# Pool start-up memsets, the sweep line index and the closing wait in a two-phase attention and four-direction convolution kernel in raw Bass

A Trainium2 kernel in raw Bass, reviewed for correctness before it was run.

## The reference

~~~python
import numpy as np
import jax
import jax.numpy as jnp
def _softmax(x, axis=-1):
    return jax.nn.softmax(x, axis=axis)
def _gelu(x):
    return jax.nn.gelu(x, approximate=True)
def _silu(x):
    return jax.nn.silu(x)
def _sigmoid(x):
    return jax.nn.sigmoid(x)
def _layernorm(x, axis=-1, eps=1e-5):
    m = jnp.mean(x, axis=axis, keepdims=True)
    v = jnp.var(x, axis=axis, keepdims=True)
    return (x - m) / jnp.sqrt(v + eps)
def _scatter_add(tgt, idx, src, axis=0):
    return tgt.at[idx].add(src)
def _segment_sum(src, seg, n):
    return jax.ops.segment_sum(src, seg, n)
kernel_name = 'mk_conv_preact_d2_conv_nchw128_c6f1c3'
def setup_inputs(seed: int = 0):
    np.random.seed(seed)
    _w = jnp.asarray
    def _rec_inputs():
        import jax
        import jax.numpy as jnp
        _gk = jax.random.key(seed)
        x = -0.0005212 + 1 * jax.random.normal(jax.random.fold_in(_gk, 1), (104, 128, 16, 16), jnp.float32)
        return x
    x = _rec_inputs()
    def _L0_conv_setup():
        import jax, jax.numpy as jnp
        import numpy as np
        import math
        C = 128
        N_HEAD = 4
        T = 26
        def _neighbors():
            angles = [(0, 90), (0, -90)]
            for i in range(1, 4):
                angles += [(0 + 45 * j, -90 + 45 * i) for j in range(8)]
            angles = np.array(angles)
            d = np.abs(angles.reshape(26, 1, 2) - angles.reshape(1, 26, 2))
            d = np.sum(np.minimum(d, 360 - d), axis=2)
            ab = d == 45
            ab[0, -8::2] = True
            ab[-8::2, 0] = True
            ab[1, 2:10:2] = True
            ab[2:10:2, 1] = True
            sel = [np.argwhere(ab[i]).reshape(-1) for i in range(26)]
            K = max((len(s) for s in sel))
            idx = np.zeros((26, K), np.int32)
            msk = np.zeros((26, K), bool)
            for i, s in enumerate(sel):
                idx[i, :len(s)] = s
                msk[i, :len(s)] = True
            return (jnp.asarray(idx), jnp.asarray(msk))
        key = jax.random.key(seed)
        ks = jax.random.split(key, 5)
        B_total = 4 * T
        x = jax.random.normal(ks[0], (B_total, C, 16, 16), dtype=jnp.float32)
        s = 1.0 / math.sqrt(C)
        w_in = jax.random.uniform(ks[1], (3 * C, C), minval=-s, maxval=s, dtype=jnp.float32)
        b_in = jnp.zeros((3 * C,), jnp.float32)
        w_out = jax.random.uniform(ks[2], (C, C), minval=-s, maxval=s, dtype=jnp.float32)
        b_out = jnp.zeros((C,), jnp.float32)
        return {'x': x, 'w_in': w_in, 'b_in': b_in, 'w_out': w_out, 'b_out': b_out}
    _L0_conv_all = _L0_conv_setup()
    _L0_conv_in = {k: v for k, v in _L0_conv_all.items() if k in ('w_in', 'b_in', 'w_out', 'b_out', )}
    del _L0_conv_all
    def _L1_conv_setup():
        import jax, jax.numpy as jnp
        import numpy as np
        K = 9
        PAD = K // 2
        def _conv1d(x, w):
            return jax.lax.conv_general_dilated(x, w, window_strides=(1,), padding=((PAD, PAD),), dimension_numbers=('NCH', 'OIH', 'NCH'))
        def _propagate(x, w, axis, reverse):
            xm = jnp.moveaxis(x, axis, 0)
            if reverse:
                xm = xm[::-1]
            def step(prev, cur):
                new = cur + jax.nn.relu(_conv1d(prev, w))
                return (new, new)
            _, outs = jax.lax.scan(step, xm[0], xm[1:])
            res = jnp.concatenate([xm[:1], outs], axis=0)
            if reverse:
                res = res[::-1]
            return jnp.moveaxis(res, 0, axis)
        key = jax.random.key(seed)
        ks = jax.random.split(key, 5)
        B, C, H, W = (16, 128, 72, 200)
        scale = 1.0 / np.sqrt(C * K)
        x = jax.random.normal(ks[0], (B, C, H, W), dtype=jnp.float32)
        w_down = jax.random.normal(ks[1], (C, C, K), dtype=jnp.float32) * scale
        w_up = jax.random.normal(ks[2], (C, C, K), dtype=jnp.float32) * scale
        w_right = jax.random.normal(ks[3], (C, C, K), dtype=jnp.float32) * scale
        w_left = jax.random.normal(ks[4], (C, C, K), dtype=jnp.float32) * scale
        return {'x': x, 'w_down': w_down, 'w_up': w_up, 'w_right': w_right, 'w_left': w_left}
    _L1_conv_all = _L1_conv_setup()
    _L1_conv_in = {k: v for k, v in _L1_conv_all.items() if k in ('w_down', 'w_up', 'w_right', 'w_left', )}
    del _L1_conv_all
    return {
        "x": x,
        "L0_conv_w_in": _L0_conv_in["w_in"],
        "L0_conv_b_in": _L0_conv_in["b_in"],
        "L0_conv_w_out": _L0_conv_in["w_out"],
        "L0_conv_b_out": _L0_conv_in["b_out"],
        "L1_conv_w_down": _L1_conv_in["w_down"],
        "L1_conv_w_up": _L1_conv_in["w_up"],
        "L1_conv_w_right": _L1_conv_in["w_right"],
        "L1_conv_w_left": _L1_conv_in["w_left"],
    }
def reference(x, L0_conv_w_in, L0_conv_b_in, L0_conv_w_out, L0_conv_b_out, L1_conv_w_down, L1_conv_w_up, L1_conv_w_right, L1_conv_w_left):
    import jax
    import jax.numpy as jnp
    def _L0_conv_ref(x, w_in, b_in, w_out, b_out):
        import jax, jax.numpy as jnp
        import numpy as np
        import math
        C = 128
        N_HEAD = 4
        T = 26
        def _neighbors():
            angles = [(0, 90), (0, -90)]
            for i in range(1, 4):
                angles += [(0 + 45 * j, -90 + 45 * i) for j in range(8)]
            angles = np.array(angles)
            d = np.abs(angles.reshape(26, 1, 2) - angles.reshape(1, 26, 2))
            d = np.sum(np.minimum(d, 360 - d), axis=2)
            ab = d == 45
            ab[0, -8::2] = True
            ab[-8::2, 0] = True
            ab[1, 2:10:2] = True
            ab[2:10:2, 1] = True
            sel = [np.argwhere(ab[i]).reshape(-1) for i in range(26)]
            K = max((len(s) for s in sel))
            idx = np.zeros((26, K), np.int32)
            msk = np.zeros((26, K), bool)
            for i, s in enumerate(sel):
                idx[i, :len(s)] = s
                msk[i, :len(s)] = True
            return (jnp.asarray(idx), jnp.asarray(msk))
        bt, c, h, w = x.shape
        B = bt // T
        L = h * w
        H = N_HEAD
        dh = c // H
        idx, msk = _neighbors()
        Kn = idx.shape[1]
        xt = x.reshape(B, T, c, L).transpose(0, 1, 3, 2)
        wq, wk, wv = jnp.split(w_in, 3, axis=0)
        bq, bk, bv = jnp.split(b_in, 3, axis=0)
        q = xt @ wq.T + bq
        kv = xt[:, idx].reshape(B, T, Kn * L, c)
        k = kv @ wk.T + bk
        v = kv @ wv.T + bv
        qh = q.reshape(B, T, L, H, dh)
        kh = k.reshape(B, T, Kn * L, H, dh)
        vh = v.reshape(B, T, Kn * L, H, dh)
        scores = jnp.einsum('btqhd,btkhd->bthqk', qh, kh) / math.sqrt(dh)
        key_bias = jnp.where(jnp.repeat(msk, L, axis=1), 0.0, -1000000000.0)
        scores = scores + key_bias[None, :, None, None, :]
        attn = jax.nn.softmax(scores, axis=-1)
        out = jnp.einsum('bthqk,btkhd->btqhd', attn, vh).reshape(B, T, L, c)
        out = out @ w_out.T + b_out
        return out.transpose(0, 1, 3, 2).reshape(bt, c, h, w)
    def _L1_conv_ref(x, w_down, w_up, w_right, w_left):
        import jax, jax.numpy as jnp
        import numpy as np
        K = 9
        PAD = K // 2
        def _conv1d(x, w):
            return jax.lax.conv_general_dilated(x, w, window_strides=(1,), padding=((PAD, PAD),), dimension_numbers=('NCH', 'OIH', 'NCH'))
        def _propagate(x, w, axis, reverse):
            xm = jnp.moveaxis(x, axis, 0)
            if reverse:
                xm = xm[::-1]
            def step(prev, cur):
                new = cur + jax.nn.relu(_conv1d(prev, w))
                return (new, new)
            _, outs = jax.lax.scan(step, xm[0], xm[1:])
            res = jnp.concatenate([xm[:1], outs], axis=0)
            if reverse:
                res = res[::-1]
            return jnp.moveaxis(res, 0, axis)
        x = _propagate(x, w_down, 2, False)
        x = _propagate(x, w_up, 2, True)
        x = _propagate(x, w_right, 3, False)
        x = _propagate(x, w_left, 3, True)
        return x
    def _gn(v, G=32, eps=1e-5):
        B_, C_, H_, W_ = v.shape
        g = v.reshape(B_, G, C_ // G, H_, W_)
        m = jnp.mean(g, axis=(2, 3, 4), keepdims=True)
        s = jnp.var(g, axis=(2, 3, 4), keepdims=True)
        return ((g - m) / jnp.sqrt(s + eps)).reshape(v.shape)
    def _ln_c(v, eps=1e-6):
        m = jnp.mean(v, axis=1, keepdims=True)
        s = jnp.var(v, axis=1, keepdims=True)
        return (v - m) / jnp.sqrt(s + eps)
    def _ln_t(v, eps=1e-5):
        m = jnp.mean(v, axis=-1, keepdims=True)
        s = jnp.var(v, axis=-1, keepdims=True)
        return (v - m) / jnp.sqrt(s + eps)
    def _to_tokens(v):
        B_, C_, H_, W_ = v.shape
        return v.reshape(B_, C_, H_ * W_).transpose(0, 2, 1)
    def _from_tokens(t, like):
        B_, C_, H_, W_ = like.shape
        return t.transpose(0, 2, 1).reshape(B_, C_, H_, W_)
    x = x + _L0_conv_ref(_gn(x), L0_conv_w_in, L0_conv_b_in, L0_conv_w_out, L0_conv_b_out)
    x = x + _L1_conv_ref(_gn(x), L1_conv_w_down, L1_conv_w_up, L1_conv_w_right, L1_conv_w_left)
    return x
_drawn_inputs = setup_inputs
def setup_inputs(seed=0):
    import zlib
    import numpy as np
    out = dict(_drawn_inputs(seed))
    spreads = {'L0_conv_b_in': (0.0, 0.36), 'L0_conv_b_out': (0.0, 0.454)}
    factors = {'L0_conv_w_in': 8.0}
    for name, (base, spread) in spreads.items():
        noise = np.random.default_rng([zlib.crc32(name.encode()), seed]).standard_normal(out[name].shape)
        drawn = base * np.exp(spread * noise) if base else spread * noise
        out[name] = jnp.asarray(drawn.astype(out[name].dtype))
    for name, factor in factors.items():
        out[name] = (out[name] * factor).astype(out[name].dtype)
    return out
~~~

## The kernel before

This version failed with a data race:

~~~text
RaceCondition: Serialization hazard (Pool instruction with Q7 core 6 writing SBUF partitions 96-111 then Pool instruction with Q7 core 0 writing SBUF partitions 96-111): the earlier instruction is Pool instruction #5 and engine Pool is only synchronized with Pool instructions through #4 when the current instruction issues; two Q7 cores both reading, or both writing, the same 16 SBUF partitions at the same time can corrupt data and hang the Pool engine (seen on trn2 hardware). Make the Pool engine wait for the earlier instruction's completion before it issues the current one.
Earlier instruction:
I-724 :  PL Memset out=[dt.float32@ones_set:[[32, 128], [1, 32]]] mode=Const constant=1065353216  update:S[constants_set]++1
Current instruction:
I-725 :  PL Memset out=[dt.float32@kstack_set+2555904:[[26624, 2], [1, 26624]]] mode=Const constant=1065353216  update:S[constants_set]++1
~~~

~~~python
from contextlib import ExitStack
import numpy as np
import concourse.bass as bass
from concourse import mybir
F32 = mybir.dt.float32
F32R = mybir.dt.float32r
ACT = mybir.ActivationFunctionType
ALU = mybir.AluOpType
AX = mybir.AxisListType
IMAGES, C, SIDE = 104, 128, 16
L = SIDE * SIDE
T = 26
B = IMAGES // T
HEADS = 4
DH = C // HEADS
SCALE = float(DH) ** -0.5
GROUP = C // 32
TAPS = 9
STEPS = SIDE - 1
QT = L // 128
UNITS = HEADS * QT
PARTS = 3 * DH
ROWS = PARTS + 2
W_Q, W_K, W_V, W_O, AVG, IDENT, BIAS = 0, 128, 256, 384, 512, 640, 768
B_Q, B_K, B_V, B_O = BIAS, BIAS + 1, BIAS + 2, BIAS + 3
SMALL = BIAS + 4
def neighbours():
    angles = [(0, 90), (0, -90)]
    for i in range(1, 4):
        angles += [(45 * j, -90 + 45 * i) for j in range(8)]
    angles = np.array(angles)
    d = np.abs(angles.reshape(T, 1, 2) - angles.reshape(1, T, 2))
    d = np.sum(np.minimum(d, 360 - d), axis=2)
    near = d == 45
    near[0, -8::2] = True
    near[-8::2, 0] = True
    near[1, 2:10:2] = True
    near[2:10:2, 1] = True
    return [[int(j) for j in np.argwhere(near[i]).reshape(-1)] for i in range(T)]
NEAR = neighbours()
UNIT0 = [2 * sum(len(n) for n in NEAR[:t]) for t in range(T + 1)]
ALL_UNITS = UNIT0[T]
PAIRS = ALL_UNITS // 2
FIRST_SLOT, END_SLOT = 8 * (0 - 3) - 4, 8 * (T + 1) + 1
SHARED = {}
for _s in range(FIRST_SLOT, END_SLOT):
    for _kind, _off in (("q", 8 * 3 - 2), ("max", 8 - 5), ("out", -8 - 7)):
        _t, _r = divmod(_s + _off, 8)
        if _r == 0 and 0 <= _t < T:
            SHARED[_kind, _t] = len(SHARED)
SHARED_USES = len(SHARED)
X_RING, Q_RING, P_RING, S_RING = 7, 4, 4, 2
KGROUP = 4
KGROUPS = [min(KGROUP, T - g) for g in range(0, T, KGROUP)]
KG = len(KGROUPS)
KPAIRS = T // 2
def ring_total(n, ring, k):
    return (n - k + ring - 1) // ring
def build(nc, x, small, w_sweep, out):
    y_dram = nc.dram_tensor("y_after_attention", (IMAGES, C, L), F32, kind="Internal").ap()
    x_b = x.rearrange("(b t) c l -> b c t l", t=T)
    y_b = y_dram.rearrange("(b t) c l -> b c t l", t=T)
    x_all = x.rearrange("i c l -> c i l")
    y_all = y_dram.rearrange("i c l -> c i l")
    out_all = out.rearrange("i c l -> c i l")
    ctx = ExitStack()
    attention = ExitStack()
    with ctx:
        def sem(name):
            return ctx.enter_context(nc.semaphore(name))
        def sb(stack, name, shape, dt=F32):
            return stack.enter_context(nc.sbuf_tensor(name, shape, dt))
        cst = sb(ctx, "cst", [128, SMALL])
        stats = sb(ctx, "stats", [128, IMAGES, 6])
        work = sb(ctx, "work", [128, 5, IMAGES])
        norm = sb(ctx, "norm", [128, 2, IMAGES])
        out_bias = sb(ctx, "out_bias", [128, 1])
        ones = sb(ctx, "ones", [128, DH])
        kstack = sb(attention, "kstack", [128, T, HEADS, L], F32R)
        v = sb(attention, "v", [128, T, QT, C])
        probs = sb(attention, "probs", [128, P_RING, HEADS * L])
        sums = sb(attention, "sums", [128, S_RING, HEADS * L])
        qstack = sb(attention, "qstack", [128, Q_RING, HEADS, L], F32R)
        g_pair = sb(attention, "g_pair", [128, 2, 2 * L])
        x_t = sb(attention, "x_t", [128, X_RING, L])
        g_q = sb(attention, "g_q", [128, 2, L])
        q_hi = sb(attention, "q_hi", [128, 2, L], F32R)
        q_lo = sb(attention, "q_lo", [128, 2, L], F32R)
        row_max = sb(attention, "row_max", [128, 2, UNITS, 2])
        neg_max = sb(attention, "neg_max", [128, UNITS])
        max_parts = sb(attention, "max_parts", [128, 2, 2 * UNITS], F32R)
        max_rows = sb(attention, "max_rows", [2 * UNITS, 2, 128], F32R)
        recip = sb(attention, "recip", [128, L])
        attn = sb(attention, "attn", [128, 2, L])
        y_t = sb(attention, "y_t", [128, 2, L])
        norm_b = sb(attention, "norm_b", [128, 2, T])
        stats_b = sb(attention, "stats_b", [128, T, 6])
        k_hi = [probs[:, 2 * i, :].bitcast(F32R) for i in range(2)]
        k_lo = [probs[:, 2 * i + 1, :].bitcast(F32R) for i in range(2)]
        attention.close()
        PI = 2 * T
        xs = [sb(ctx, f"xs{p}", [128, PI, SIDE, SIDE]) for p in range(2)]
        w_raw = sb(ctx, "w_raw", [128, 2, TAPS * C])
        w_hi = sb(ctx, "w_hi", [128, 4, TAPS * C], F32R)
        w_lo = sb(ctx, "w_lo", [128, 4, TAPS * C], F32R)
        row_hi = sb(ctx, "row_hi", [128, 2, SIDE * T], F32R)
        row_lo = sb(ctx, "row_lo", [128, 2, SIDE * T], F32R)
        y_back = sb(ctx, "y_back", [128, 2, 4 * L])
        ps_t = [ctx.enter_context(nc.psum_tensor(f"ps_t{i}", [128, 512], F32)) for i in range(3)]
        ps_m = [ctx.enter_context(nc.psum_tensor(f"ps_m{i}", [128, 512], F32)) for i in range(2)]
        ps_o = [ctx.enter_context(nc.psum_tensor(f"ps_o{i}", [128, 512], F32)) for i in range(2)]
        ps_x = ctx.enter_context(nc.psum_tensor("ps_x", [128, 512], F32))
        s_small = sem("small_loaded")
        s_const = sem("constants_set")
        s_pre = [sem(f"prepass_x_loaded{i}") for i in range(P_RING)]
        s_read = sem("prepass_x_read")
        s_link = sem("dve_step")
        s_mean = sem("channel_means_made")
        s_var = sem("channel_variances_made")
        s_veps = sem("group_variance_plus_eps_made")
        s_ob = sem("value_bias_projected")
        s_ob2 = sem("output_bias_made")
        s_avg = sem("group_average_made")
        s_rt = sem("square_root_made")
        s_start = sem("sample_may_start")
        s_normb = sem("norm_of_sample_ready")
        s_xk = [sem(f"key_x_loaded{i}") for i in range(2)]
        s_g = sem("key_g_made")
        s_kp = sem("keys_and_values_projected")
        s_khi = sem("key_hi_made")
        s_klo = sem("key_lo_made")
        s_v = sem("values_copied")
        s_ks = [sem(f"keys_stacked{i}") for i in range(2)]
        s_xt = [sem(f"x_t_loaded{i}") for i in range(X_RING)]
        s_gq = sem("query_g_made")
        s_qp = sem("query_projected")
        s_qhi = sem("query_hi_made")
        s_qlo = sem("query_lo_made")
        s_qs = [sem(f"query_stacked{i}") for i in range(Q_RING)]
        s_ms = [sem(f"row_scores_made{i}") for i in range(2)]
        s_mr = [sem(f"row_max_made{i}") for i in range(2)]
        s_neg = sem("negative_max_made")
        s_mhi = sem("max_hi_made")
        s_mp = sem("max_parts_made")
        s_mt = sem("max_transposed")
        s_mc = sem("max_rows_copied")
        s_mk = [sem(f"max_stacked{i}") for i in range(2)]
        s_t = sem("scores_made")
        s_e = sem("exp_made")
        s_pv = sem("values_product_made")
        s_ps = sem("pair_summed")
        s_d = sem("row_sums_made")
        s_rc = sem("row_sums_inverted")
        s_n = sem("attention_divided")
        s_op = sem("output_projected")
        s_y = sem("y_made")
        s_st = sem("y_stats_made")
        s_ys = [sem(f"y_stored{i}") for i in range(2)]
        s_w = [sem(f"sweep_w_loaded{i}") for i in range(2)]
        s_wsp = sem("sweep_w_split")
        s_whi = sem("sweep_w_hi_made")
        s_yl = [sem(f"first_pair_y_loaded{i}") for i in range(2 * T // 4)]
        s_yl2 = sem("second_pair_y_loaded")
        s_xn = [sem(f"pair_normalised{i}") for i in range(2)]
        s_cv = [sem(f"conv_made{i}") for i in range(2)]
        s_new = [sem(f"new_row_made{i}") for i in range(2)]
        s_hi = [sem(f"row_hi_made{i}") for i in range(2)]
        s_lo = [sem(f"row_lo_made{i}") for i in range(2)]
        s_yb = [sem(f"y_reloaded{i}") for i in range(2)]
        s_yp = sem("pair_b_y_reloaded")
        s_fa = sem("first_pair_added")
        s_fb = sem("second_pair_added")
        s_out = sem("out_stored")
        PRE = IMAGES // 4
        PG = PI // 4
        PER_KS = [12 * 16 * ring_total(KG, 2, i) for i in range(2)]
        FINAL_SPLITS = 62
        block = ctx.enter_context(nc.Block())
        def stack_keys(queue, k, n, h, parts):
            for part in parts:
                src = (k_hi, k_lo, k_hi)[part][k % 2]
                queue.dma_start(
                    kstack[DH * part:DH * part + DH, KGROUP * k:KGROUP * k + n, h, :].bitcast(F32),
                    src[DH * h:DH * h + DH, 0:n * L].bitcast(F32).rearrange("c (i l) -> c i l", l=L)
                ).then_inc(s_ks[k % 2], 16)
        def store(queue, pair, k, added):
            queue.wait_ge(added, k + 1)
            queue.dma_start(out_all[:, pair * PI + 4 * k:pair * PI + 4 * k + 4, :],
                            xs[pair][:, 4 * k:4 * k + 4, :, :].rearrange("c i h w -> c i (h w)")
                            ).then_inc(s_out, 16)
        def parts_of(row, c):
            return row[:, c, :].rearrange("c (p i) -> c p i", i=T)
        def place(d, j):
            return j if d % 2 == 0 else STEPS - j
        def line(xp, c, d, at):
            one = xp[:, c * T:c * T + T, bass.ds(at, 1), :] if d < 2 else xp[:, c * T:c * T + T, :, bass.ds(at, 1)]
            return one.rearrange("c i a w -> c (a w) i") if d < 2 else one.rearrange("c i h a -> c (h a) i")
        @block.sync
        def _(sp):
            sp.dma_start(cst[:, :], small).then_inc(s_small, 16)
            for n in range(PRE):
                if n >= P_RING:
                    sp.wait_ge(s_read, n - P_RING + 1)
                sp.dma_start(probs[:, n % P_RING, :].rearrange("c (i l) -> c i l", l=L),
                             x_all[:, 4 * n:4 * n + 4, :]).then_inc(s_pre[n % P_RING], 16)
            with sp.Fori(0, B) as b:
                sp.wait_ge(s_start, b + 1)
                xb = x_b[b]
                def load_keys_x(k):
                    n = KGROUPS[k]
                    sp.dma_start(sums[:, k % 2, 0:n * L].rearrange("c (i l) -> c i l", l=L),
                                 xb[:, KGROUP * k:KGROUP * k + n, :]).then_inc(s_xk[k % 2], 16)
                load_keys_x(0)
                load_keys_x(1)
                for k in range(KG):
                    last_pair = (KGROUP * k + KGROUPS[k]) // 2
                    if k + 2 < KG:
                        sp.wait_ge(s_g, b * KPAIRS + last_pair)
                        load_keys_x(k + 2)
                    sp.wait_ge(s_klo, b * KPAIRS + last_pair)
                    n = KGROUPS[k]
                    for h in range(2):
                        stack_keys(sp, k, n, h, (0, 1, 2))
                for s in range(FIRST_SLOT, END_SLOT):
                    t, r = divmod(s + 24 - 3, 8)
                    if r == 0 and 0 <= t < T:
                        sp.wait_ge(s_qlo, b * T + t + 1)
                        for h in range(HEADS):
                            for part, src in enumerate((q_hi, q_hi, q_lo)):
                                sp.dma_start(qstack[DH * part:DH * part + DH, t % Q_RING, h, :].bitcast(F32),
                                             src[DH * h:DH * h + DH, t % 2, :].bitcast(F32)
                                             ).then_inc(s_qs[t % Q_RING], 16)
            sp.wait_ge(s_start, B + 1)
            for i in range(2):
                sp.wait_ge(s_ys[i], 16 * B * ring_total(T, 2, i))
            for d in range(2):
                sp.dma_start(w_raw[:, d, :], w_sweep[:, d, :]).then_inc(s_w[d], 16)
            for k in range(PG):
                sp.dma_start(xs[0][:, 4 * k:4 * k + 4, :, :].rearrange("c i h w -> c i (h w)"),
                             y_all[:, 4 * k:4 * k + 4, :]).then_inc(s_yl[k], 16)
            for d in range(2, 4):
                sp.wait_ge(s_wsp, d - 1)
                sp.dma_start(w_raw[:, d - 2, :], w_sweep[:, d, :]).then_inc(s_w[d - 2], 16)
            for k in range(PG):
                sp.dma_start(xs[1][:, 4 * k:4 * k + 4, :, :].rearrange("c i h w -> c i (h w)"),
                             y_all[:, PI + 4 * k:PI + 4 * k + 4, :]).then_inc(s_yl2, 16)
            for k in range(PG):
                if k >= 2:
                    sp.wait_ge(s_fa, k - 1)
                sp.dma_start(y_back[:, k % 2, :].rearrange("c (i l) -> c i l", l=L),
                             y_all[:, 4 * k:4 * k + 4, :]).then_inc(s_yb[k % 2], 16)
                if k >= 1:
                    store(sp, 0, k - 1, s_fa)
            store(sp, 0, PG - 1, s_fa)
            sp.wait_ge(s_out, 16 * PG)
            sp.dma_start(xs[0][:, :, :, :].rearrange("c i h w -> c i (h w)"),
                         y_all[:, PI:2 * PI, :]).then_inc(s_yp, 16)
            for k in range(PG):
                store(sp, 1, k, s_fb)
            sp.wait_ge(s_out, 16 * 2 * PG)
        @block.gpsimd
        def _(pool):
            pool.memset(ones[:, :], 1.0).then_inc(s_const, 1)
            pool.memset(kstack[PARTS:ROWS, :, :, :].bitcast(F32), 1.0).then_inc(s_const, 1)
            with pool.Fori(0, B) as b:
                for p in range(PAIRS):
                    pool.wait_ge(s_e, b * 2 * ALL_UNITS + 4 * p + 4)
                    if p >= S_RING:
                        pool.wait_ge(s_d, b * PAIRS + p - S_RING + 1)
                    nc.gpsimd.tensor_tensor(sums[:, p % S_RING, :], probs[:, 2 * p % P_RING, :],
                                            probs[:, (2 * p + 1) % P_RING, :], ALU.add).then_inc(s_ps, 1)
            pool.wait_ge(s_start, B + 2)
            pool.wait_ge(s_yl2, 16 * PG)
            for i in range(PI):
                last = nc.gpsimd.tensor_scalar(xs[1][:, i, :, :], xs[1][:, i, :, :],
                                               norm[:, 0, PI + i:PI + i + 1], norm[:, 1, PI + i:PI + i + 1],
                                               ALU.mult, ALU.add)
            last.then_inc(s_xn[1], 1)
            for c in range(2):
                pool.wait_ge(s_lo[c], FINAL_SPLITS)
            for k in range(PG):
                pool.wait_ge(s_yb[k % 2], 16 * (k // 2 + 1))
                part = xs[0][:, 4 * k:4 * k + 4, :, :].rearrange("c i h w -> c (i h w)")
                nc.gpsimd.tensor_tensor(part, part, y_back[:, k % 2, :], ALU.add).then_inc(s_fa, 1)
        @block.scalar
        def _(act):
            act.wait_ge(s_small, 16)
            act.wait_ge(s_veps, 1)
            nc.scalar.activation(work[:, 3, :], work[:, 2, :], ACT.Sqrt).then_inc(s_rt, 1)
            with act.Fori(0, B) as b:
                act.wait_ge(s_start, b + 1)
                xb = x_b[b]
                for p in range(KPAIRS):
                    k, j = divmod(p, 2)
                    act.wait_ge(s_kp, b * 2 * KPAIRS + 2 * p + 1)
                    if k >= 2 and j == 0:
                        act.wait_ge(s_ks[k % 2], b * PER_KS[k % 2] + 12 * 16 * (k // 2))
                    nc.scalar.activation(k_hi[k % 2][:, 512 * j:512 * j + 512], ps_t[p % 2][:, :], ACT.Identity,
                                         bias=cst[:, B_K:B_K + 1]).then_inc(s_khi, 1)
                    act.wait_ge(s_kp, b * 2 * KPAIRS + 2 * p + 2)
                    nc.scalar.activation(v[:, 2 * p:2 * p + 2, :, :].rearrange("p i k c -> p (i k c)"),
                                         ps_m[p % 2][:, :], ACT.Copy).then_inc(s_v, 1)
                    if j == 1 or p == KPAIRS - 1:
                        act.wait_ge(s_klo, b * KPAIRS + p + 1)
                        for h in range(2, HEADS):
                            stack_keys(act, k, KGROUPS[k], h, (0, 1, 2))
                for s in range(FIRST_SLOT, END_SLOT):
                    t, r = divmod(s + 24 + 4, 8)
                    if r == 0 and 0 <= t < T:
                        if t >= X_RING:
                            act.wait_ge(s_y, b * T + t - X_RING + 1)
                        act.dma_start(x_t[:, t % X_RING, :], xb[:, t, :]).then_inc(s_xt[t % X_RING], 16)
                    t, u = divmod(s, 8)
                    if 0 <= t < T and u < 2 * len(NEAR[t]):
                        n = UNIT0[t] + u
                        for half in range(2):
                            act.wait_ge(s_t, b * 2 * ALL_UNITS + 2 * n + half + 1)
                            if half == 0 and n >= P_RING:
                                act.wait_ge(s_pv, b * ALL_UNITS + n - P_RING + 1)
                                act.wait_ge(s_ps, b * PAIRS + (n - P_RING) // 2 + 1)
                            nc.scalar.activation(probs[:, n % P_RING, 512 * half:512 * half + 512],
                                                 ps_t[(2 * n + half) % 3][:, :], ACT.Exp,
                                                 scale=SCALE).then_inc(s_e, 1)
                    t, r = divmod(s + 24 - 2, 8)
                    if r == 0 and 0 <= t < T:
                        act.wait_ge(s_qp, b * T + t + 1)
                        if t >= 2:
                            act.wait_ge(s_qs[(t - 2) % Q_RING], b * 192 * ring_total(T, Q_RING, (t - 2) % Q_RING)
                                        + 192 * ((t - 2) // Q_RING + 1))
                        nc.scalar.activation(q_hi[:, t % 2, :], ps_x[:, 0:L], ACT.Identity,
                                             bias=cst[:, B_Q:B_Q + 1]).then_inc(s_qhi, 1)
                    t, r = divmod(s + 8 - 6, 8)
                    if r == 0 and 0 <= t < T:
                        act.wait_ge(s_mc, b * T + t + 1)
                        for part in range(2):
                            act.dma_start(
                                qstack[PARTS + part:PARTS + part + 1, t % Q_RING, :, :].bitcast(F32)
                                .rearrange("p h (k l) -> p (h k) l", l=128),
                                max_rows[UNITS * part:UNITS * part + UNITS, t % 2, :].bitcast(F32)
                            ).then_inc(s_mk[t % 2], 16)
                    t, r = divmod(s - 16 - 1, 8)
                    if (r == 0 and 0 <= t < T) or s == END_SLOT - 1:
                        t = min(t, T - 1) if r == 0 else T - 1
                        act.wait_ge(s_y, b * T + t + 1)
                        act.dma_start(y_b[b][:, t, :], y_t[:, t % 2, :]).then_inc(s_ys[t % 2], 16)
            act.wait_ge(s_veps, 2)
            nc.scalar.activation(work[:, 3, :], work[:, 2, :], ACT.Sqrt).then_inc(s_rt, 1)
            for pair in range(2):
                done, splits = 4 * STEPS * pair, FINAL_SPLITS * pair
                for d in range(4):
                    if d % 2 == 0:
                        if d == 0:
                            act.wait_ge(s_xn[pair], 1)
                        for c in range(2):
                            if splits:
                                act.wait_ge(s_lo[c], splits)
                            nc.scalar.activation(parts_of(row_hi, c), line(xs[pair], c, d, 0),
                                                 ACT.Copy).then_inc(s_hi[c], 1)
                        splits += 1
                    with act.Fori(1, STEPS + 1) as j:
                        for c in range(2):
                            act.wait_ge(s_new[c], j + done)
                            nc.scalar.activation(parts_of(row_hi, c), line(xs[pair], c, d, place(d, j)),
                                                 ACT.Copy).then_inc(s_hi[c], 1)
                    done += STEPS
                    splits += STEPS
        @block.vector
        def _(dve):
            vec = nc.vector
            links = [0]
            def link(ins):
                links[0] += 1
                ins.then_inc(s_link, 1)
                dve.wait_ge(s_link, links[0])
            def norm_tables(which):
                mean, var, t2, root, scratch = (work[:, i, :] for i in range(5))
                link(vec.tensor_tensor(t2, stats[:, :, 1], stats[:, :, 4], ALU.subtract))
                link(vec.tensor_scalar(scratch, t2, 0.5, None, ALU.mult))
                link(vec.tensor_tensor(t2, scratch, scratch, ALU.mult))
                link(vec.tensor_tensor(var, stats[:, :, 2], stats[:, :, 5], ALU.add))
                link(vec.scalar_tensor_tensor(var, var, 1.0 / L, t2, ALU.mult, ALU.add))
                link(vec.tensor_tensor(scratch, stats[:, :, 1], stats[:, :, 4], ALU.add))
                vec.tensor_scalar(mean, scratch, 0.5, None, ALU.mult).then_inc(s_mean, 1)
                dve.wait_ge(s_avg, 2 * which + 1)
                link(vec.tensor_tensor(t2, mean, ps_x[:, 0:IMAGES], ALU.subtract))
                link(vec.tensor_tensor(scratch, t2, t2, ALU.mult))
                link(vec.tensor_scalar(norm[:, 1, :], ps_x[:, 0:IMAGES], -1.0, None, ALU.mult))
                vec.tensor_tensor(var, scratch, var, ALU.add).then_inc(s_var, 1)
                dve.wait_ge(s_avg, 2 * which + 2)
                vec.tensor_scalar(t2, ps_x[:, 128:128 + IMAGES], 1e-5, None, ALU.add).then_inc(s_veps, 1)
                dve.wait_ge(s_rt, which + 1)
                scale = norm[:, 0, :]
                link(vec.reciprocal(scale, root))
                link(vec.tensor_tensor(scratch, scale, scale, ALU.mult))
                link(vec.tensor_tensor(scratch, scratch, t2, ALU.mult))
                link(vec.tensor_scalar(scratch, scratch, -0.5, 1.5, ALU.mult, ALU.add))
                link(vec.tensor_tensor(scale, scale, scratch, ALU.mult))
                return vec.tensor_tensor(norm[:, 1, :], norm[:, 1, :], scale, ALU.mult)
            for n in range(PRE):
                dve.wait_ge(s_pre[n % P_RING], 16 * (n // P_RING + 1))
                for i in range(4):
                    last = vec.bn_stats(stats[:, 4 * n + i, :], probs[:, n % P_RING, L * i:L * i + L])
                last.then_inc(s_read, 1)
            dve.wait_ge(s_read, PRE)
            dve.wait_ge(s_small, 16)
            dve.wait_ge(s_ob, 1)
            vec.tensor_scalar(out_bias[:, :], ps_x[:, 256:257], cst[:, B_O:B_O + 1], None, ALU.add).then_inc(s_ob2, 1)
            norm_tables(0).then_inc(s_start, 1)
            with dve.Fori(0, B) as b:
                dve.wait_ge(s_start, b + 1)
                vec.tensor_copy(norm_b[:, :, :], norm[:, :, bass.ds(b * T, T)]).then_inc(s_normb, 1)
                dve.wait_ge(s_normb, b + 1)
                def key_g(p):
                    k, j = divmod(p, 2)
                    if j == 0:
                        dve.wait_ge(s_xk[k % 2], b * 16 * ring_total(KG, 2, k % 2) + 16 * (k // 2 + 1))
                    if p >= 2:
                        dve.wait_ge(s_kp, b * 2 * KPAIRS + 2 * p - 2)
                    for i in range(2):
                        m = 2 * p + i
                        last = vec.tensor_scalar(g_pair[:, p % 2, L * i:L * i + L],
                                                 sums[:, k % 2, L * (2 * j + i):L * (2 * j + i) + L],
                                                 norm_b[:, 0, m:m + 1], norm_b[:, 1, m:m + 1], ALU.mult, ALU.add)
                    last.then_inc(s_g, 1)
                key_g(0)
                for p in range(KPAIRS):
                    if p + 1 < KPAIRS:
                        key_g(p + 1)
                    k, j = divmod(p, 2)
                    dve.wait_ge(s_khi, b * KPAIRS + p + 1)
                    vec.scalar_tensor_tensor(k_lo[k % 2][:, 512 * j:512 * j + 512], ps_t[p % 2][:, :],
                                             cst[:, B_K:B_K + 1],
                                             k_hi[k % 2][:, 512 * j:512 * j + 512].bitcast(F32),
                                             ALU.add, ALU.subtract).then_inc(s_klo, 1)
                for s in range(FIRST_SLOT, END_SLOT):
                    t, r = divmod(s - 16, 8)
                    if r == 0 and 0 <= t < T:
                        dve.wait_ge(s_op, b * T + t + 1)
                        if t >= 2:
                            dve.wait_ge(s_ys[t % 2], b * 16 * ring_total(T, 2, t % 2) + 16 * (t // 2))
                        vec.scalar_tensor_tensor(y_t[:, t % 2, :], ps_x[:, 0:L], out_bias[:, 0:1],
                                                 x_t[:, t % X_RING, :], ALU.add, ALU.add).then_inc(s_y, 1)
                        dve.wait_ge(s_y, b * T + t + 1)
                        vec.bn_stats(stats_b[:, t, :], y_t[:, t % 2, :]).then_inc(s_st, 1)
                    t, w = divmod(s + 12, 8)
                    if 0 <= t < T:
                        for half in range(2):
                            n = len(NEAR[t][2 * half:2 * half + 2])
                            dve.wait_ge(s_ms[half], b * T * UNITS + UNITS * t + w + 1)
                            vec.tensor_reduce(row_max[:, t % 2, w, half:half + 1], ps_m[half][:, 0:n * L],
                                              AX.X, ALU.max).then_inc(s_mr[half], 1)
                        if w == UNITS - 1:
                            for half in range(2):
                                dve.wait_ge(s_mr[half], b * T * UNITS + UNITS * (t + 1))
                            vec.tensor_reduce(neg_max[:, :], row_max[:, t % 2, :, :], AX.X, ALU.max,
                                              negate=True).then_inc(s_neg, 1)
                            dve.wait_ge(s_neg, b * T + t + 1)
                            if t >= 2:
                                dve.wait_ge(s_mt, b * T + t - 1)
                            vec.tensor_copy(max_parts[:, t % 2, 0:UNITS], neg_max[:, :]).then_inc(s_mhi, 1)
                            dve.wait_ge(s_mhi, b * T + t + 1)
                            vec.tensor_tensor(max_parts[:, t % 2, UNITS:2 * UNITS], neg_max[:, :],
                                              max_parts[:, t % 2, 0:UNITS].bitcast(F32),
                                              ALU.subtract).then_inc(s_mp, 1)
                    t, r = divmod(s + 24 - 1, 8)
                    if r == 0 and 0 <= t < T:
                        dve.wait_ge(s_xt[t % X_RING], b * 16 * ring_total(T, X_RING, t % X_RING)
                                    + 16 * (t // X_RING + 1))
                        if t >= 2:
                            dve.wait_ge(s_qp, b * T + t - 1)
                        vec.tensor_scalar(g_q[:, t % 2, :], x_t[:, t % X_RING, :], norm_b[:, 0, t:t + 1],
                                          norm_b[:, 1, t:t + 1], ALU.mult, ALU.add).then_inc(s_gq, 1)
                    t, r = divmod(s + 24 - 3, 8)
                    if r == 0 and 0 <= t < T:
                        dve.wait_ge(s_qhi, b * T + t + 1)
                        vec.scalar_tensor_tensor(q_lo[:, t % 2, :], ps_x[:, 0:L], cst[:, B_Q:B_Q + 1],
                                                 q_hi[:, t % 2, :].bitcast(F32),
                                                 ALU.add, ALU.subtract).then_inc(s_qlo, 1)
                    t, r = divmod(s - 8 - 4, 8)
                    if r == 0 and 0 <= t < T:
                        dve.wait_ge(s_d, b * PAIRS + UNIT0[t + 1] // 2)
                        if t >= 1:
                            dve.wait_ge(s_n, b * T + t)
                        vec.reciprocal(recip[:, :], ps_o[t % 2][:, L:2 * L]).then_inc(s_rc, 1)
                        dve.wait_ge(s_rc, b * T + t + 1)
                        if t >= 2:
                            dve.wait_ge(s_op, b * T + t - 1)
                        vec.tensor_tensor(attn[:, t % 2, :], ps_o[t % 2][:, 0:L], recip[:, :],
                                          ALU.mult).then_inc(s_n, 1)
                    t, r = divmod(s + 8 - 6, 8)
                    if r == 0 and 0 <= t < T:
                        dve.wait_ge(s_mt, b * T + t + 1)
                        if t >= 2:
                            dve.wait_ge(s_mk[t % 2], b * 32 * ring_total(T, 2, t % 2) + 32 * (t // 2))
                        vec.tensor_copy(max_rows[:, t % 2, :], ps_x[0:2 * UNITS, 0:128]).then_inc(s_mc, 1)
                dve.wait_ge(s_st, b * T + T)
                for i in range(2):
                    dve.wait_ge(s_ys[i], b * 16 * ring_total(T, 2, i) + 16 * ring_total(T, 2, i))
                vec.tensor_copy(stats[:, bass.ds(b * T, T), :], stats_b[:, :, :]).then_inc(s_start, 1)
            dve.wait_ge(s_start, B + 1)
            norm_tables(1).then_inc(s_start, 1)
            dve.wait_ge(s_start, B + 2)
            def split_weights(d):
                dve.wait_ge(s_w[d % 2], 16 * (d // 2 + 1))
                vec.tensor_copy(w_hi[:, d, :], w_raw[:, d % 2, :]).then_inc(s_whi, 1)
                dve.wait_ge(s_whi, d + 1)
                vec.tensor_tensor(w_lo[:, d, :], w_raw[:, d % 2, :], w_hi[:, d, :].bitcast(F32),
                                  ALU.subtract).then_inc(s_wsp, 1)
            split_weights(0)
            split_weights(1)
            for k in range(PG):
                dve.wait_ge(s_yl[k], 16)
                for i in range(4 * k, 4 * k + 4):
                    last = vec.tensor_scalar(xs[0][:, i, :, :], xs[0][:, i, :, :],
                                             norm[:, 0, i:i + 1], norm[:, 1, i:i + 1], ALU.mult, ALU.add)
            last.then_inc(s_xn[0], 1)
            for pair in range(2):
                done, splits = 4 * STEPS * pair, FINAL_SPLITS * pair
                def row_parts(c, d, at, count):
                    dve.wait_ge(s_hi[c], count)
                    vec.tensor_tensor(parts_of(row_lo, c), line(xs[pair], c, d, at),
                                      parts_of(row_hi, c).bitcast(F32), ALU.subtract).then_inc(s_lo[c], 1)
                for d in range(4):
                    if d % 2 == 0:
                        splits += 1
                        for c in range(2):
                            row_parts(c, d, 0, splits)
                    with dve.Fori(1, STEPS + 1) as j:
                        for c in range(2):
                            dve.wait_ge(s_cv[c], j + done)
                            now = line(xs[pair], c, d, place(d, j))
                            vec.scalar_tensor_tensor(now, ps_t[c][:, 0:SIDE * T].rearrange("c (p i) -> c p i", i=T),
                                                     0.0, now, ALU.max, ALU.add).then_inc(s_new[c], 1)
                            row_parts(c, d, place(d, j), j + splits)
                    if pair == 0 and d == 0:
                        split_weights(2)
                        split_weights(3)
                    done += STEPS
                    splits += STEPS
            dve.wait_ge(s_yp, 16)
            for k in range(PG):
                part = xs[1][:, 4 * k:4 * k + 4, :, :].rearrange("c i h w -> c (i h w)")
                back = xs[0][:, 4 * k:4 * k + 4, :, :].rearrange("c i h w -> c (i h w)")
                vec.tensor_tensor(part, part, back, ALU.add).then_inc(s_fb, 1)
        @block.tensor
        def _(pe):
            mm = nc.tensor.matmul
            def group_averages(which):
                pe.wait_ge(s_mean, which + 1)
                mm(ps_x[:, 0:IMAGES], cst[:, AVG:AVG + 128], work[:, 0, :], start=True, stop=True).then_inc(s_avg, 1)
                pe.wait_ge(s_var, which + 1)
                mm(ps_x[:, 128:128 + IMAGES], cst[:, AVG:AVG + 128], work[:, 1, :],
                   start=True, stop=True).then_inc(s_avg, 1)
            pe.wait_ge(s_small, 16)
            mm(ps_x[:, 256:257], cst[:, W_O:W_O + 128], cst[:, B_V:B_V + 1], start=True, stop=True).then_inc(s_ob, 1)
            pe.wait_ge(s_ob2, 1)
            group_averages(0)
            pe.wait_ge(s_const, 2)
            with pe.Fori(0, B) as b:
                pe.wait_ge(s_start, b + 1)
                for p in range(KPAIRS):
                    pe.wait_ge(s_g, b * KPAIRS + p + 1)
                    if p >= 2:
                        pe.wait_ge(s_klo, b * KPAIRS + p - 1)
                    mm(ps_t[p % 2][:, :], cst[:, W_K:W_K + 128], g_pair[:, p % 2, :],
                       start=True, stop=True).then_inc(s_kp, 1)
                    if p >= 2:
                        pe.wait_ge(s_v, b * KPAIRS + p - 1)
                    for i in range(2 * QT):
                        last = mm(ps_m[p % 2][:, 128 * i:128 * i + 128], g_pair[:, p % 2, 128 * i:128 * i + 128],
                                  cst[:, W_V:W_V + 128], start=True, stop=True)
                    last.then_inc(s_kp, 1)
                pe.wait_ge(s_v, b * KPAIRS + KPAIRS)
                pe.wait_ge(s_klo, b * KPAIRS + KPAIRS)
                def shared_bank(kind, t):
                    n = SHARED[kind, t]
                    if n:
                        (before, tb), = [u for u in SHARED if SHARED[u] == n - 1]
                        pe.wait_ge({"q": s_qlo, "max": s_mc, "out": s_y}[before], b * T + tb + 1)
                for s in range(FIRST_SLOT, END_SLOT):
                    t, w = divmod(s + 12, 8)
                    if 0 <= t < T:
                        h, qt = divmod(w, QT)
                        if (t, w) == (0, 0):
                            for i in range(2):
                                pe.wait_ge(s_ks[i], b * PER_KS[i] + PER_KS[i])
                        if w == 0:
                            pe.wait_ge(s_qs[t % Q_RING], b * 192 * ring_total(T, Q_RING, t % Q_RING)
                                       + 192 * (t // Q_RING + 1))
                        for half in range(2):
                            if UNITS * t + w:
                                pe.wait_ge(s_mr[half], b * T * UNITS + UNITS * t + w)
                            for i, m in enumerate(NEAR[t][2 * half:2 * half + 2]):
                                last = mm(ps_m[half][:, L * i:L * i + L],
                                          qstack[0:PARTS, t % Q_RING, h, 128 * qt:128 * qt + 128],
                                          kstack[0:PARTS, m, h, :], start=True, stop=True)
                            last.then_inc(s_ms[half], 1)
                    t, u = divmod(s, 8)
                    if 0 <= t < T and u < 2 * len(NEAR[t]):
                        n = UNIT0[t] + u
                        m, kt = NEAR[t][u // 2], u % 2
                        if u == 0:
                            pe.wait_ge(s_mk[t % 2], b * 32 * ring_total(T, 2, t % 2) + 32 * (t // 2 + 1))
                        for half in range(2):
                            if 2 * n + half >= 3:
                                pe.wait_ge(s_e, b * 2 * ALL_UNITS + 2 * n + half - 2)
                            for i in range(2):
                                last = mm(ps_t[(2 * n + half) % 3][:, L * i:L * i + L],
                                          kstack[0:ROWS, m, 2 * half + i, 128 * kt:128 * kt + 128],
                                          qstack[0:ROWS, t % Q_RING, 2 * half + i, :], start=True, stop=True)
                            last.then_inc(s_t, 1)
                    t, u = divmod(s - 1, 8)
                    if 0 <= t < T and u < 2 * len(NEAR[t]):
                        n = UNIT0[t] + u
                        m, kt = NEAR[t][u // 2], u % 2
                        if u == 0 and t >= 2:
                            pe.wait_ge(s_n, b * T + t - 1)
                        pe.wait_ge(s_e, b * 2 * ALL_UNITS + 2 * n + 2)
                        for h in range(HEADS):
                            last = mm(ps_o[t % 2][DH * h:DH * h + DH, 0:L], v[:, m, kt, DH * h:DH * h + DH],
                                      probs[:, n % P_RING, L * h:L * h + L],
                                      start=(u == 0), stop=(u == 2 * len(NEAR[t]) - 1), skip_group_check=True)
                        last.then_inc(s_pv, 1)
                    t, r = divmod(s - 4, 8)
                    if r % 2 == 0 and 0 <= t < T and r // 2 < len(NEAR[t]):
                        n = UNIT0[t] // 2 + r // 2
                        pe.wait_ge(s_ps, b * PAIRS + n + 1)
                        for h in range(HEADS):
                            last = mm(ps_o[t % 2][DH * h:DH * h + DH, L:2 * L], ones[:, :],
                                      sums[:, n % S_RING, L * h:L * h + L],
                                      start=False, stop=(r // 2 == len(NEAR[t]) - 1), skip_group_check=True)
                        last.then_inc(s_d, 1)
                    t, r = divmod(s + 24 - 2, 8)
                    if r == 0 and 0 <= t < T:
                        shared_bank("q", t)
                        pe.wait_ge(s_gq, b * T + t + 1)
                        mm(ps_x[:, 0:L], cst[:, W_Q:W_Q + 128], g_q[:, t % 2, :], start=True, stop=True).then_inc(s_qp, 1)
                    t, r = divmod(s + 8 - 5, 8)
                    if r == 0 and 0 <= t < T:
                        shared_bank("max", t)
                        pe.wait_ge(s_mp, b * T + t + 1)
                        mm(ps_x[0:2 * UNITS, 0:128], max_parts[:, t % 2, :].bitcast(F32),
                           cst[:, IDENT:IDENT + 128], start=True, stop=True).then_inc(s_mt, 1)
                    t, r = divmod(s - 8 - 7, 8)
                    if r == 0 and 0 <= t < T:
                        shared_bank("out", t)
                        pe.wait_ge(s_n, b * T + t + 1)
                        mm(ps_x[:, 0:L], cst[:, W_O:W_O + 128], attn[:, t % 2, :], start=True, stop=True).then_inc(s_op, 1)
            group_averages(1)
            for pair in range(2):
                done, splits = 0, FINAL_SPLITS * pair
                for d in range(4):
                    if pair == 0:
                        pe.wait_ge(s_wsp, d + 1)
                    if d % 2 == 0:
                        splits += 1
                    with pe.Fori(0, STEPS) as j:
                        for c in range(2):
                            pe.wait_ge(s_lo[c], j + splits)
                            taps = sorted(range(TAPS), key=lambda k: abs(k - TAPS // 2))
                            for k in taps:
                                shift = k - TAPS // 2
                                lo, hi = max(0, -shift) * T, (SIDE - max(0, shift)) * T
                                for w, row in ((w_hi, row_hi), (w_lo, row_hi), (w_hi, row_lo)):
                                    last = mm(ps_t[c][:, lo:hi], w[:, d, C * k:C * k + C],
                                              row[:, c, lo + shift * T:hi + shift * T],
                                              start=(k == taps[0] and w is w_hi and row is row_hi),
                                              stop=(k == taps[-1] and row is row_lo))
                            last.then_inc(s_cv[c], 1)
                    splits += STEPS
def kernel(x, L0_conv_w_in, L0_conv_b_in, L0_conv_w_out, L0_conv_b_out,
           L1_conv_w_down, L1_conv_w_up, L1_conv_w_right, L1_conv_w_left):
    import concourse.bacc as _bacc
    from concourse.bass_utils import run_bass_kernel_spmd as _run
    w_in = np.asarray(L0_conv_w_in)
    average = np.kron(np.eye(C // GROUP, dtype=np.float32), np.full((GROUP, GROUP), 1.0 / GROUP, np.float32))
    small = np.concatenate(
        [w_in[C * i:C * i + C].T for i in range(3)]
        + [np.asarray(L0_conv_w_out).T, average, np.eye(128, dtype=np.float32),
           np.asarray(L0_conv_b_in).reshape(3, C).T, np.asarray(L0_conv_b_out).reshape(C, 1)], axis=1)
    sweeps = np.stack([np.asarray(w) for w in (L1_conv_w_down, L1_conv_w_up, L1_conv_w_right, L1_conv_w_left)])
    arrays = {
        "x_dram": np.ascontiguousarray(np.asarray(x).reshape(IMAGES, C, L)),
        "small_dram": np.ascontiguousarray(small),
        "sweep_dram": np.ascontiguousarray(sweeps.transpose(2, 0, 3, 1).reshape(C, 4, TAPS * C)),
    }
    nc = _bacc.Bacc("TRN2", target_bir_lowering=False, num_devices=1)
    args = [nc.dram_tensor(name, a.shape, F32, kind="ExternalInput").ap() for name, a in arrays.items()]
    out = nc.dram_tensor("out_dram", (IMAGES, C, L), F32, kind="ExternalOutput").ap()
    build(nc, *args, out)
    r = _run(nc, [arrays], core_ids=[0])
    return r.results[0]["out_dram"].reshape(IMAGES, C, SIDE, SIDE)
~~~

## The change

The kernel runs neighbour attention over four samples of 26 images, then four directional convolution sweeps over two halves of the batch, with every semaphore written by hand. This revision makes Pool wait for its first memset before it issues the second, which starts at partition 96. It writes the reversed line index as `j * -1 + STEPS` and evaluates it once per trip on the Vector engine with `snap`. It also makes the Vector engine wait for its last row split before the final residual add.

~~~diff
--- before.py
+++ after.py
@@ -190,9 +190,9 @@
                             ).then_inc(s_out, 16)
         def parts_of(row, c):
             return row[:, c, :].rearrange("c (p i) -> c p i", i=T)
         def place(d, j):
-            return j if d % 2 == 0 else STEPS - j
+            return j if d % 2 == 0 else j * -1 + STEPS
         def line(xp, c, d, at):
             one = xp[:, c * T:c * T + T, bass.ds(at, 1), :] if d < 2 else xp[:, c * T:c * T + T, :, bass.ds(at, 1)]
             return one.rearrange("c i a w -> c (a w) i") if d < 2 else one.rearrange("c i h a -> c (h a) i")
         @block.sync
@@ -260,8 +260,9 @@
             sp.wait_ge(s_out, 16 * 2 * PG)
         @block.gpsimd
         def _(pool):
             pool.memset(ones[:, :], 1.0).then_inc(s_const, 1)
+            pool.wait_ge(s_const, 1)
             pool.memset(kstack[PARTS:ROWS, :, :, :].bitcast(F32), 1.0).then_inc(s_const, 1)
             with pool.Fori(0, B) as b:
                 for p in range(PAIRS):
                     pool.wait_ge(s_e, b * 2 * ALL_UNITS + 4 * p + 4)
@@ -525,19 +526,22 @@
                         splits += 1
                         for c in range(2):
                             row_parts(c, d, 0, splits)
                     with dve.Fori(1, STEPS + 1) as j:
+                        at = dve.snap(place(d, j))
                         for c in range(2):
                             dve.wait_ge(s_cv[c], j + done)
-                            now = line(xs[pair], c, d, place(d, j))
+                            now = line(xs[pair], c, d, at)
                             vec.scalar_tensor_tensor(now, ps_t[c][:, 0:SIDE * T].rearrange("c (p i) -> c p i", i=T),
                                                      0.0, now, ALU.max, ALU.add).then_inc(s_new[c], 1)
-                            row_parts(c, d, place(d, j), j + splits)
+                            row_parts(c, d, at, j + splits)
                     if pair == 0 and d == 0:
                         split_weights(2)
                         split_weights(3)
                     done += STEPS
                     splits += STEPS
+            for c in range(2):
+                dve.wait_ge(s_lo[c], 2 * FINAL_SPLITS)
             dve.wait_ge(s_yp, 16)
             for k in range(PG):
                 part = xs[1][:, 4 * k:4 * k + 4, :, :].rearrange("c i h w -> c (i h w)")
                 back = xs[0][:, 4 * k:4 * k + 4, :, :].rearrange("c i h w -> c (i h w)")
~~~

## The check

The check is the build for the chip, then a run in the instruction-level simulator with its race detector on. The run must end, and the outputs must be finite and agree with the reference within bounds. The ways it can end:

A. it passes
B. a data race: two accesses to the same memory (SBUF, PSUM or DRAM) that nothing orders, a PSUM bank conflict among them
C. a semaphore race: a wait that different increments can meet, or an increment or clear that is not ordered with a wait and can change what the wait sees
D. deadlock or hang: instructions wait on each other for ever, whether the build finds the cycle, the simulator stops, or the run times out
E. NaN or inf turns up in an output or on the way
F. wrong values: finite, but they differ from the reference by more than the check allows
G. a read of memory that was never written or still holds another tile's data, or an access out of bounds
H. the build refuses the kernel: no space, an operand or instruction that the hardware rules do not allow, or a check of the builder such as low-precision accumulation
I. the chip stops the program with an error

## The review, before the run

**Reported fault.** `pool.wait_ge(s_const, 1)` now sits between the two memsets, so Q7 core 0 cannot write partitions 96-111 while core 6 still does. Pool's next instruction covers 128 partitions and needs the second memset finished. It waits on `s_e`, which follows `s_t`, and PE waited `s_const` 2 before that. All later Pool instructions span 128 partitions, so cores keep their own partitions.

**Memory used twice.** `xs`, the sweep weights, the row buffers and `y_back` reuse the attention addresses. `xs[0]` plus `xs[1]` is 106,496 bytes per partition, exactly `kstack`. SP enters after `s_start` B+1. That follows the last `s_ys`, hence the last `s_y`, `s_op`, `s_n` and `s_d`. PE had waited every `s_e`, `s_ps`, `s_qs`, `s_mk` and `s_ks` by then. Pool and DVE enter the sweep phase at B+2. Safe.

**Key phase.**
- `k_hi` and `k_lo` live in `probs`. Each group makes 12 DMAs, 192 counts, and ACT waits `12 * 16 * (k // 2)` before reuse.
- The first `probs` write by Exp follows PE's wait for both `PER_KS` totals.
- `s_kp` rises twice per pair, and every wait counts it so.

**Slot loop.** `UNIT0[26]` is 192 and `PAIRS` is 96.
- `ps_t`: the wait `2 * n + half - 2` frees the bank used three halves earlier.
- `probs`: the `s_pv` and `s_ps` waits cover unit n-4.
- `sums`: the wait is `s_d` at p-1.
- `ps_x` users fall at slots 8t-22, 8t-3 and 8t+15. `shared_bank` waits for the previous user's reader, always in an earlier slot.
- `qstack`: the write for t follows `s_qlo(t)`, behind PE's projection at 8t-22. Scores of t-4 end by 8t-25.
- Waits point to the same or an earlier slot without closing a ring. The final store for t=25 is issued at `END_SLOT - 1`.

**`ps_o`, two groups in one bank.** Value products open with `start=(u == 0)` at slot 8t+1. The row sums use `start=False` from 8t+4, in other columns of the same quadrants. The Trainium skill's PSUM page says a first matmul clears the bits of the whole bank on its quadrants, so the first sum overwrites and later ones add. Reuse at t+2 waits `s_n`.

**Sweeps.** Each direction makes 15 steps, and directions 0 and 2 add one split: 60 + 2 = 62 = `FINAL_SPLITS`.
- PE waits start at 1, 16, 32 and 47 in pair 0, matching DVE's `s_lo` and ACT's `s_hi`.
- The chain `s_lo`, `s_cv`, `s_new`, `s_hi` protects `row_hi`, `row_lo` and `ps_t[c]`.
- The centre tap comes first and covers all 416 columns. Shifted ranges stay inside the row.
- The new closing wait, 124, equals the total.

**Same-engine dependencies on DVE.** `norm_tables` uses `link`. `neg_max`, `recip`, `y_t` and `w_hi` each have their own wait. No unordered read after write remains.

**Tail.** `y_back` reload waits `s_fa` k-1. Reloading `xs[0]` waits for all 13 stores.

**Numerics and initialisation.** The 96-row stack forms hi·hi, hi·lo and lo·hi, and the maximum enters as two rows against ones. The value bias is folded into `out_bias`, valid because softmax sums to one. Rows 96-97 of `qstack` arrive under `s_mk`; every stacked column is written before use.

**Least trusted.** `at = dve.snap(place(d, j))`, and the negative multiplier that ACT uses without a snap. By value, j = 1..15 gives 14..0 backwards and 1..15 forwards, inside 16 lines. The old expression reached simulation; the new form rests on the builder accepting an expression in `snap` and keeping its bounds. After that comes the shared bank of `ps_o`.

Chances: A 60%, B 10%, C 3%, D 4%, E 3%, F 8%, G 3%, H 8%, I 1%.

Forecast: A

## The result

The version passed the check.

## Why

**The Pool memsets.** The version before decides this one. Its run stopped on `ones` and `kstack` rows 96-97: Q7 core 6 could still be writing partitions 96-111 for the first memset while core 0 wrote in the same block for the second. The second memset starts at partition 96, so core 0 serves that block there. `pool.wait_ge(s_const, 1)` makes Pool see the first memset complete before the second issues. The race is gone and the run ends clean. Without that line the printed hazard returns.

Pool's next compute instruction starts at partition 0, so it needs the second memset finished. It waits on `s_e`, which follows `s_t`, and PE issues nothing in the sample loop before `pe.wait_ge(s_const, 2)`.

**The closing wait on DVE.** Each direction makes 15 splits, and directions 0 and 2 add one each, so a pair makes 62 and both make 124. `dve.wait_ge(s_lo[c], 2 * FINAL_SPLITS)` equals the total; one more would hang.

DVE's reads of its own new lines were already ordered: it waits `s_hi[c]`, which ACT raises after `s_new[c]`. The closing wait adds that the last `row_parts` reads of `xs[1]` are complete before the final add overwrites `xs[1]`. Pool has the matching wait for `xs[0]`: `pool.wait_ge(s_lo[c], FINAL_SPLITS)`. Whether the run needs it on DVE is not run, because the version before stopped earlier.

**The line index.** For j = 1..15, `j * -1 + STEPS` gives 14..0 and the forward case gives 1..15, all inside 16 lines. DVE computes it once per trip into `at` and uses it for the update and the split. ACT uses the expression directly. The builder took both forms. Whether `STEPS - j` would also have served is not settled: the version before got far enough to report a race, but not to the sweeps.

**Two accumulations in one `ps_o` bank.** The value product opens with `start=(u == 0)` at slot 8t+1, and the row sums begin at 8t+4 with `start=False` in columns L to 2L. The Trainium skill's PSUM page says a first matmul clears the written-bits of its whole bank on the quadrants it writes. The first row sum therefore overwrites and later ones add. `start=True` there would clear the bits under the running value product, and its next matmul would overwrite the partial result.

**The shared bank `ps_x`.** Its users run at slots 8t-22, 8t-3 and 8t+15. `shared_bank` makes PE wait for the previous user's reader: `s_qlo`, `s_mc` or `s_y`.

**Memory used twice.** `xs[0]` and `xs[1]` together take as many bytes per partition as `kstack`, 106,496. SP waits `s_start` at B+1 and all of `s_ys` before it loads them, which follows the last read of the attention buffers.

**Numerics.** The 96-row stacks keep hi·hi, hi·lo and lo·hi. The pass shows the result is within the check's bounds, not by how much.

The edits went in together, so no run isolates the `snap`, the index form or the closing wait.

## On a chip

The pass covers the build and the simulator with its race detector; no run on a chip is shown. The Trainium skill's PSUM page says a mistake over the written-bits gives wrong numbers and no error on silicon, so the shared `ps_o` bank would still deserve a comparison with the reference there. That the chip rounds the float32r products as the simulator does rests on nothing shown.

## The review in hindsight

The forecast was right. The deciding step was to tie the printed hazard to the added `pool.wait_ge(s_const, 1)` and then to ask whether any later Pool instruction changes its partition mapping. It also found the `s_e`, `s_t`, `s_const` chain that keeps the second memset ahead of Pool's next work. Counting 62 splits per pair and 124 in all closed the hang question for the new DVE wait.

One real gap: of the closing wait the review says only that 124 "equals the total". It does not say which accesses the wait orders. The code shows it: `row_parts` reads `xs[1]` on DVE, and the final add on DVE overwrites it, with no conv after it to carry the order round through PE. The review's doubt about `snap` and the negative multiplier was fair, since the run of the version before had stopped ahead of the sweeps.

## What to carry to other kernels

When a Pool instruction starts at a partition other than the one before it, the same 16 partitions can fall to different Q7 cores; where both read or both write them, make Pool wait for the first instruction's completion before the second, directly or through a chain such as `s_e`, `s_t`, `s_const` here. After fixing a reported race, trace everything behind the point where the run stopped, because that run did not exercise it. For a wait added after loops, count the increments over every trip and also name the read and the write that it orders.
